# A change to a kernel

A Trainium2 kernel in raw Bass. Each change is traced through the code before it is run; then its result is given, and at the end why.

## The inputs

The reference program's inputs, by name, type and shape:

~~~text
x: float32 [4, 128, 64, 64]
L0_conv_Wq: float32 [128, 128]
L0_conv_bq: float32 [128]
L0_conv_Wk: float32 [128, 128]
L0_conv_bk: float32 [128]
L0_conv_Wv: float32 [128, 128]
L0_conv_bv: float32 [128]
L0_conv_Wo: float32 [128, 128]
L0_conv_bo: float32 [128]
L0_conv_gamma: float32 [128]
L0_conv_beta: float32 [128]
L1_conv_conv_spatial_w: float32 [128, 128, 3, 3]
L1_conv_conv_spatial_b: float32 [128]
L1_conv_conv_spectral_w: float32 [256, 256, 1, 1]
L1_conv_conv_spectral_b: float32 [256]
L1_conv_in_proj_w: float32 [512, 128]
L1_conv_conv1d_w: float32 [256, 1, 4]
L1_conv_conv1d_b: float32 [256]
L1_conv_x_proj_w: float32 [40, 256]
L1_conv_dt_proj_w: float32 [256, 8]
L1_conv_dt_proj_b: float32 [256]
L1_conv_A_log: float32 [256, 16]
L1_conv_D: float32 [256]
L1_conv_out_proj_w: float32 [128, 256]
~~~

## The kernel

This version passes the check below. Parts that the changes do not touch are left out, as marked.

~~~python
import numpy as np
import concourse.bass as bass
import concourse.mybir as mybir
from contextlib import ExitStack
F32, F32R = mybir.dt.float32, mybir.dt.float32r
ACT = mybir.ActivationFunctionType
ALU = mybir.AluOpType
AX = mybir.AxisListType
B, C, H, W = 4, 128, 64, 64
L = H * W
HEADS = 4
D = C // HEADS
SCALE = D ** -0.5
CH = 512
NCH = L // CH
NT = L // 128
PAIRS = NT // 2
QUADS = NT // 4
LN_EPS = 1e-5
LN_EXP = "natural_log_exp_and_others"
PARTS = 3 * D
SHIFT = PARTS + 2
def pipelined(e, n, depth, emit):
    lead = depth - 1 + (depth - 1) % 2
    for step in range(lead):
        emit(step, step % 2, [s for s in range(depth) if 0 <= step - s < n])
    with e.Fori(lead // 2, n // 2) as k:
        for r in range(2):
            emit(k * 2 + r, r, list(range(depth)))
    for step in range(n, n + depth - 1):
        emit(step, step % 2, [s for s in range(depth) if 0 <= step - s < n])
def clear(nc, sems):
    def part(e, n):
        for s in sems[n::4]:
            e.sem_clear(s)
    with nc.Block() as block:
        @block.vector
        def _(dve):
            part(dve, 0)
        @block.scalar
        def _(act):
            part(act, 1)
        @block.tensor
        def _(pe):
            part(pe, 2)
        @block.gpsimd
        def _(pool):
            part(pool, 3)
def layer0(nc, x, w, z_ext, nb=B):
    qk_split = nc.dram_tensor("qk_split", [2, 2, C, L], F32, kind="Internal").ap()
    with ExitStack() as ctx:
        def sb(name, shape, dt=F32):
            return ctx.enter_context(nc.sbuf_tensor(name, shape, dt))
        names = []
        def sem(name):
            s = ctx.enter_context(nc.semaphore(name))
            names.append(s)
            return s
        ps = ctx.enter_context(nc.psum_tensor("ps", [128, 8, CH], F32))
        w_sb = sb("w_sb", [C, 4, C])
# ... lines 61 to 80 left out
        def work(i):
            if i < 8:
                return exps[:, i // 2, CH * (i % 2):CH * (i % 2) + CH]
            i -= 8
            return split_buf[:, i // 4, i // 2 % 2, i % 2, :].bitcast(F32)
        loaded = sem("loaded")
        made = sem("made")
# ... lines 88 to 104 left out
            def _(pool):
                pool.memset(heads_out[:, 0, 0:W], 0.0).then_inc(zero_ready, 1)
                pool.memset(ones_d[:, :], 1.0)
                pool.memset(eps[:, :], LN_EPS)
                pool.memset(ones_c[:, :], 1.0 / C)
            @block.vector
            def _(dve):
                for buf in range(2):
                    nc.vector.memset(k_st[PARTS:128, buf, :].bitcast(F32), 1.0)
                dve.wait_ge(loaded, 16 * (12 + 2 * B))
                for r in range(0, 128, D):
                    nc.vector.tensor_copy(sel_o[r:r + D, :], id_sb[r:r + D, r:r + D])
# ... lines 117 to 123 left out
        def load_split(sp, head, i, c0, c1, done):
            for n, part in enumerate(((0, 1, 0), (0, 0, 1))[i]):
                sp.dma_start((q_st, k_st)[i][D * n:D * n + D, head % 2, c0 * CH:c1 * CH].bitcast(F32),
                             qk_split[i, part, D * head:D * head + D, c0 * CH:c1 * CH]).then_inc(done, 16)
        def project(b):
            with nc.Block() as block:
# ... lines 130 to 138 left out
                    def load(c, r):
                        sp.wait_ge(x_used, c + 1)
                        sp.dma_start(xc(r), x[b, :, bass.ts(c, CH)]).then_inc(x_in[r], 16)
                    def store(c, r):
                        sp.wait_ge(split_ready, c + 3)
                        for i in range(2):
                            for part in range(2):
                                sp.dma_start(qk_split[i, part, :, bass.ts(c, CH)], hilo(r, i, part).bitcast(F32)
                                             ).then_inc((st_even, st_odd)[r], 16)
# ... lines 148 to 162 left out
                def _(pe):
                    with pe.Fori(0, NCH // 4) as k:
                        for n in range(4):
# ... lines 166 to 169 left out
                            for i in range(2):
                                nc.tensor.matmul(ps[:, 3 * r + i, :], w_sb[:, i, :], xc(n),
                                                 start=True, stop=True).then_inc(q_proj, 1)
                            for j in range(CH // 128):
                                last = nc.tensor.matmul(ps[:, 3 * r + 2, 128 * j:128 * j + 128],
                                                        xc(n)[:, 128 * j:128 * j + 128], w_sb[:, 2, :],
                                                        start=True, stop=True)
                            last.then_inc(x_used, 1)
                @block.scalar
# ... lines 179 to 221 left out
        def attend(h, nxt):
            MAX_BANK, EXP_BANK, OUT_BANK, DEN_BANK = 0, 3, 6, 7
            buf, nbuf = (h or 0) % 2 if h is not None else None, nxt % 2 if nxt is not None else None
            def over_chunks(e, part, lead=None):
                if lead:
                    lead()
                with e.Fori(0, NCH // 2 - 1) as k:
                    for r in range(2):
                        part(k * 2 + r, r)
                for r in range(2):
                    part(NCH - 2 + r, r)
            def pair_sum(u):
                return split_buf[:, u // 4 % 2, u // 2 % 2, u % 2, :].bitcast(F32)
            def free_from(c, t):
                return c * NT + (t if t > 1 else t + 1)
            with nc.Block() as block:
                @block.sync
# ... lines 239 to 246 left out
                    def preload():
                        if h is not None:
                            sp.wait_ge(sexp_ready, NCH * NT)
                        for i in range(2):
                            load_split(sp, nxt + 1, i, 0, 1, first_loaded)
# ... lines 252 to 254 left out
                    def store_den(c):
                        sp.wait_ge(den_read, c + 2)
                        row = c * 16 + 4 * h
                        sp.dma_start(denom[row:row + 4, :], den_parts[::D, :]).then_inc(den_stored, 16)
# ... lines 259 to 275 left out
                def _(pe):
                    def max_tile(c, r, t):
                        if t and t % (CH // 128) == 0:
                            pe.wait_ge(q_piece[t // (CH // 128)], 48)
                        if t == 0 and r:
                            pe.wait_ge(k_rest, 48)
                        pe.wait_ge(smax_done, free_from(c, t))
                        nc.tensor.matmul(ps[:, MAX_BANK + t % 3, :], q_st[0:PARTS, nbuf, 128 * t:128 * t + 128],
                                         k_st[0:PARTS, nbuf, bass.ts(c, CH)], start=True, stop=True).then_inc(smax_ready, 1)
                    def exp_tile(c, t):
                        pe.wait_ge(exp_done, free_from(c, t))
                        nc.tensor.matmul(ps[:, EXP_BANK + t % 3, :], k_st[0:SHIFT, buf, 128 * t:128 * t + 128],
                                         q_st[0:SHIFT, buf, bass.ts(c, CH)], start=True, stop=True).then_inc(sexp_ready, 1)
                    def scores(c, r, v):
                        for t in range(4 * v, 4 * v + 4):
                            if nxt is not None:
                                max_tile(c, r, t)
                            if h is not None:
                                exp_tile(c, t)
                    def transpose_max():
                        pe.wait_ge(mneg_ready, 1)
                        nc.tensor.transpose(ps[0:NT, 0, 0:128], mneg[:, :], id_sb[:, :]).then_inc(mt_ready, 1)
# ... lines 298 to 317 left out
                    def part(c, r):
                        for v in range(QUADS):
                            if v + 1 < QUADS:
                                scores(c, r, v + 1)
                            elif not isinstance(c, int) or c + 1 < NCH:
                                scores(c + 1, 1 - r, 0)
                            if h is not None:
                                attn_v(c, r, v)
# ... lines 326 to 329 left out
                def _(act):
                    if h is None:
                        return
                    act.sem_inc(exp_done, 2)
                    act.sem_inc(out_read, 1)
                    def read_out(c):
                        act.wait_ge(av_done, c * PAIRS + PAIRS + 4)
                        nc.scalar.copy(heads_out[:, h, bass.ts(c, CH)], ps[:, OUT_BANK, :]).then_inc(out_read, 1)
                    def part(c, r):
                        for t in range(NT):
                            act.wait_ge(sexp_ready, c * NT + t + 1)
                            u, half = t // 2, t % 2
                            if half == 0:
                                act.wait_ge(av_done, c * PAIRS + u + 1)
                                act.wait_ge(summed, c * PAIRS + u + 5)
                            nc.scalar.activation(exps[:, u % 4, CH * half:CH * half + CH], ps[:, EXP_BANK + t % 3, :],
                                                 ACT.Exp, scale=SCALE).then_inc(exp_done, 1)
                            if t == 3 and (not isinstance(c, int) or c > 0):
                                read_out(c - 1)
# ... lines 349 to 355 left out
                def _(pool):
                    if h is None:
                        return
                    pool.sem_inc(av_done, 4)
                    pool.sem_inc(summed, 8)
                    pool.sem_inc(sum_used, 8)
                    with pool.Fori(0, NCH) as c:
                        for u in range(PAIRS):
                            pool.wait_ge(exp_done, c * NT + 2 * u + 4)
                            pool.wait_ge(sum_used, c * PAIRS + u + 1)
                            pool.tensor_tensor(pair_sum(u), exps[:, u % 4, 0:CH], exps[:, u % 4, CH:2 * CH], ALU.add).then_inc(summed, 1)
                @block.vector
                def _(dve):
# ... lines 369 to 372 left out
                    def read_den(c):
                        dve.wait_ge(sum_used, c * PAIRS + PAIRS + 8)
                        dve.wait_ge(den_stored, c * 16 + 16)
                        nc.vector.tensor_copy(den_parts[:, :], ps[:, DEN_BANK, :]).then_inc(den_read, 1)
                    def part(c, r):
                        for t in range(NT):
                            if nxt is not None:
                                dve.wait_ge(smax_ready, c * NT + t + 1)
                                nc.vector.tensor_reduce(mpart[:, c, t:t + 1], ps[:, MAX_BANK + t % 3, :], AX.X, ALU.max).then_inc(smax_done, 1)
                            if t == 3 and h is not None and (not isinstance(c, int) or c > 0):
                                read_den(c - 1)
# ... lines 384 to 388 left out
                    if nxt is not None:
                        dve.wait_ge(smax_done, NCH * NT + 2)
                        nc.vector.tensor_reduce(mneg[:, :], mpart[:, :, :].rearrange("p c t -> p t c"), AX.X, ALU.max,
                                                negate=True).then_inc(mneg_ready, 1)
                        dve.wait_ge(mt_ready, 1)
                        nc.vector.tensor_copy(mrow[:, 0, :], ps[0:NT, 0, 0:128]).then_inc(mrow_hi, 1)
# ... lines 395 to 399 left out
        def take_v():
            with nc.Block() as block:
                @block.vector
                def _(dve):
                    nc.vector.tensor_copy(v_cur[:, :, :, :], v_next[:, :, :, :])
# ... lines 405 to 410 left out
        def finish(b):
            X_IN, RECIP, NORMED, Y, CENTRED, SQUARE, RSTD = range(7)
            buf = lambda what, r: work(2 * what + r)
            Z, SCALED = range(2)
            with nc.Block() as block:
                @block.sync
                def _(sp):
                    sp.sem_inc(y_ready, 2)
                    with sp.Fori(0, NCH // 2) as k:
                        for r in range(2):
                            c = k * 2 + r
                            sp.wait_ge(y_ready, c + 1)
                            sp.dma_start(buf(X_IN, r), x[b, :, bass.ts(c, CH)]).then_inc((x_even, x_odd)[r], 16)
                    for i in range(2):
                        sp.wait_ge(z_ready, (NCH // 2, NCH)[i])
                        sp.dma_start(z_ext[b, :, W + i * L // 2:W + (i + 1) * L // 2], heads_out[:, Z, i * L // 2:(i + 1) * L // 2]
                                     ).then_inc(z_stored, 16)
                    sp.wait_ge(z_stored, 32)
                @block.tensor
                def _(pe):
                    for step in range(NCH + 3):
                        c = step
                        if c < NCH:
                            if c:
                                pe.wait_ge(log_d, c)
                            nc.tensor.matmul(ps[:, 1, :], sel_d[:, c, :], denom[:, :], start=True, stop=True).then_inc(d_ready, 1)
                            pe.wait_ge(normed, c + 2)
                            for h in range(HEADS):
                                ins = nc.tensor.matmul(ps[D * h:D * h + D, 0, :], sel_o[:, :],
                                                       heads_out[:, h, c * CH:c * CH + CH], start=True, stop=True)
                            ins.then_inc(o_ready, 1)
                        c, r = step - 1, (step - 1) % 2
                        if 0 <= c < NCH:
                            pe.wait_ge(normed, c + 3)
                            pe.wait_ge(y_ready, c + 1)
                            nc.tensor.matmul(ps[:, 2 + r, :], w_sb[:, 3, :], buf(NORMED, r), start=True, stop=True).then_inc(wo_ready, 1)
                        c, r = step - 2, step % 2
                        if 0 <= c < NCH:
                            pe.wait_ge(y_ready, c + 3)
                            pe.wait_ge(centred, c + 1)
                            nc.tensor.matmul(ps[:, 4 + r, :], ones_c[:, :], buf(Y, r), start=True, stop=True).then_inc(mean_ready, 1)
                        c, r = step - 3, (step - 3) % 2
                        if 0 <= c < NCH:
                            pe.wait_ge(squared, c + 1)
                            pe.wait_ge(rstd_ready, c + 1)
                            nc.tensor.matmul(ps[:, 6 + r, :], ones_c[:, :], buf(SQUARE, r), start=True, stop=True).then_inc(var_ready, 1)
                @block.scalar
                def _(act):
                    act.sem_inc(rstd_ready, 2)
                    nc.scalar.preload_act_table_set(LN_EXP)
                    def emit(step, par, stages):
                        if 0 in stages:
                            c, r = step, par
                            act.wait_ge(d_ready, c + 1)
                            act.wait_ge(normed, c + 1)
                            nc.scalar.activation(buf(RECIP, r), ps[:, 1, :], ACT.Ln).then_inc(log_d, 1)
                            act.wait_ge(log_d, c + 1)
                            nc.scalar.activation(buf(RECIP, r), buf(RECIP, r), ACT.Exp, scale=-1.0).then_inc(recip_d, 1)
                        if 2 in stages:
                            c, r = step - 2, par
                            act.wait_ge(centred, c + 3)
                            nc.scalar.activation(buf(SQUARE, r), buf(CENTRED, r), ACT.Square).then_inc(squared, 1)
                        if 3 in stages:
                            c, r = step - 3, (par - 3) % 2
                            act.wait_ge(var_ready, c + 1)
                            act.wait_ge(scaled, c + 1)
                            nc.scalar.activation(buf(RSTD, r), ps[:, 6 + r, :], ACT.Ln, bias=eps[:, 0:1]).then_inc(log_v, 1)
                            act.wait_ge(log_v, c + 1)
                            nc.scalar.activation(buf(RSTD, r), buf(RSTD, r), ACT.Exp, scale=-0.5).then_inc(rstd_ready, 1)
                        if 4 in stages:
                            c = step - 4
                            act.wait_ge(scaled, c + 3)
                            nc.scalar.activation(heads_out[:, Z, bass.ts(c, CH)], heads_out[:, SCALED, bass.ts(c, CH)], ACT.Identity,
                                                 bias=bias[:, 4:5], scale=bias[:, 3:4]).then_inc(z_ready, 1)
                    pipelined(act, NCH, 5, emit)
                @block.vector
                def _(dve):
# ... lines 488 to 490 left out
                    def emit(step, par, stages):
                        if 0 in stages:
                            c, r = step, par
                            dve.wait_ge(o_ready, c + 1)
                            dve.wait_ge(recip_d, c + 1)
                            nc.vector.tensor_tensor(buf(NORMED, r), ps[:, 0, :], buf(RECIP, r), ALU.mult).then_inc(normed, 1)
                        if 1 in stages:
                            c, r = step - 1, (par - 1) % 2
                            dve.wait_ge((x_even, x_odd)[r], (c - r) * 8 + 16)
                            dve.wait_ge(wo_ready, c + 1)
                            nc.vector.scalar_tensor_tensor(buf(Y, r), ps[:, 2 + r, :], bias[:, 2:3], buf(X_IN, r), ALU.add, ALU.add
                                                           ).then_inc(y_ready, 1)
                        if 2 in stages:
                            c, r = step - 2, par
                            dve.wait_ge(mean_ready, c + 1)
                            dve.wait_ge(scaled, c + 1)
                            nc.vector.tensor_tensor(buf(CENTRED, r), buf(Y, r), ps[:, 4 + r, :], ALU.subtract).then_inc(centred, 1)
                        if 3 in stages:
                            c, r = step - 3, (par - 3) % 2
                            dve.wait_ge(rstd_ready, c + 3)
                            nc.vector.tensor_tensor(heads_out[:, SCALED, bass.ts(c, CH)], buf(CENTRED, r), buf(RSTD, r), ALU.mult
                                                    ).then_inc(scaled, 1)
                    pipelined(dve, NCH, 4, emit)
            clear(nc, finish_sems)
        def batch(b, last):
            take_v()
            for h in range(HEADS):
                if h == HEADS - 1:
                    if not last:
                        project(b + 1)
                    attend(h, None if last else 0)
                else:
                    attend(h, h + 1)
            finish(b)
        project(0)
        attend(None, 0)
        if nb > 1:
            with nc.Fori(0, nb - 1) as b:
                batch(b, False)
        batch(nb - 1, True)
def denominators():
    m = np.zeros((128, NCH, HEADS, D), np.float32)
    for c in range(NCH):
        for h in range(HEADS):
            m[16 * c + 4 * h:16 * c + 4 * h + 4, c, h] = 1
    return m.reshape(128, NCH, 128)
ST = 16
GC = 128 // ST
INNER = 2 * C
LC = 512
STEPS = L // LC
ROWS = LC // W
HALO = (ROWS + 2) * W
GROUPS = INNER // GC
RANK = 8
def layer1(nc, z_ext, w, out, nb=B):
    NIT = nb * STEPS
    with ExitStack() as ctx:
        def sb(name, shape, dt=F32):
            return ctx.enter_context(nc.sbuf_tensor(name, shape, dt))
        names = []
        def sem(name):
            s = ctx.enter_context(nc.semaphore(name))
            names.append(s)
            return s
        ps = ctx.enter_context(nc.psum_tensor("ps1", [128, 8, CH], F32))
        DT_BANK, U_BANK, Y_BANK, O_BANK, ITEM_BANK = 0, 2, 4, 5, 6
        win = sb("win", [C, 2 * INNER])
        wtap = sb("wtap", [C, 4, INNER])
        wxd = sb("wxd", [128, 2, 128])
        wdt = sb("wdt", [128, INNER])
        sel_b = sb("sel_b", [128, 128])
        sel_c = sb("sel_c", [128, 128])
        sel_g = sb("sel_g", [128, 8, 128], F32R)
        sel_y = sb("sel_y", [128, 4, 32])
        wconv = sb("wconv", [C, 9, C])
        wspec = sb("wspec", [C, 4, C])
        wmix = sb("wmix", [C, 4, C])
        hilb = sb("hilb", [128, 128])
        wout = sb("wout", [128, 2, C])
        cols = sb("cols", [128, 9])
        a_neg = sb("a_neg", [128, GROUPS])
        carry = sb("carry", [128, STEPS + 1, GROUPS])
        row0 = sb("row0", [128, STEPS, W])
        hil0 = sb("hil0", [128, W])
        za = sb("za", [128, 2, HALO])
        zp = sb("zp", [128, 2, ROWS + 2, W + 2])
        zj = sb("zj", [128, 2, LC])
        xs = sb("xs", [128, 2, 2, LC])
        gz = sb("gz", [128, 2, 2, LC])
        s_dt = sb("s_dt", [128, 2, 4, LC], F32R)
        s_u = sb("s_u", [128, 2, 4, LC], F32R)
        b_rep = sb("b_rep", [128, 2, LC])
        c_rep = sb("c_rep", [128, 2, LC])
        g_t = sb("g_t", [128, 2, LC])
        o_sb = sb("o_sb", [128, 2, LC])
        stage_j = sb("stage_j", [128, ROWS, W])
        edt = sb("edt", [128, 2, LC])
        dt = sb("dt", [128, 2, LC])
        ux = sb("ux", [128, 2, LC])
        xd = sb("xd", [128, LC])
        yt = sb("yt", [128, 2, LC])
        NDA, NBU, NHH, NHC = 8, 4, 8, 8
        d_a = sb("d_a", [128, NDA, LC])
        b_u = sb("b_u", [128, NBU, LC])
        hh = sb("hh", [128, NHH, LC])
        hc = sb("hc", [128, NHC, LC])
        loaded, mixed, a_exp, carry_zero, row_zero, halved = [sem(n) for n in (
            "loaded1", "mixed", "a_exp", "carry_zero", "row_zero", "halved")]
        NLOAD = 15 * 16
        with nc.Block() as block:
            @block.sync
            def _(sp):
                for dst, src in (
                        (win[:, :], w["win"]), (xs[:, :, :, :].rearrange("p a b c -> p (a b c)")[:, 0:4 * INNER],
                                                w["taps"].rearrange("(o k) e -> o (k e)", o=1).to_broadcast([C, 4 * INNER])),
                        (wxd[:, :, :], w["wxd"]), (wdt[:, :], w["wdt"]), (sel_b[:, :], w["sel_b"]), (sel_c[:, :], w["sel_c"]),
                        (hh[:, 0:2, :].rearrange("p a b -> p (a b)"), w["sel_g"]), (sel_y[:, :, :], w["sel_y"]),
                        (wconv[:, :, :], w["wconv"]), (wspec[:, :, :], w["wspec"]), (hilb[:, :], w["hilb"]),
                        (hil0[:, :], w["hil0"].to_broadcast([128, W])), (wout[:, :, :], w["wout"]), (cols[:, :], w["cols"]),
                        (a_neg[:, :], w["a_log"])):
                    sp.dma_start(dst, src).then_inc(loaded, 16)
                sp.wait_ge(loaded, NLOAD)
            @block.gpsimd
            def _(pool):
                pool.memset(zp[:, :, :, :], 0.0)
                pool.memset(carry[:, :, :], 0.0)
                pool.memset(row0[:, :, :], 0.0).then_inc(row_zero, 1)
            @block.scalar
            def _(act):
                act.wait_ge(loaded, NLOAD)
                nc.scalar.activation(a_neg[:, :], a_neg[:, :], ACT.Exp).then_inc(a_exp, 1)
                act.wait_ge(a_exp, 1)
                nc.scalar.mul(a_neg[:, :], a_neg[:, :], -1.0)
            @block.vector
            def _(dve):
                dve.wait_ge(loaded, NLOAD)
                nc.vector.tensor_copy(sel_g[:, :, :].rearrange("p a b -> p (a b)"), hh[:, 0:2, :].rearrange("p a b -> p (a b)"))
                nc.vector.tensor_tensor(wtap[:, :, :],
                                        xs[:, :, :, :].rearrange("p a b c -> p (a b c)")[:, 0:4 * INNER].rearrange("p (k e) -> p k e", k=4),
                                        win[:, 0:INNER].rearrange("p (o e) -> p o e", o=1).to_broadcast([C, 4, INNER]), ALU.mult)
                RR, RI, IR, II = range(4)
                nc.vector.tensor_tensor(wmix[:, 0, :], wspec[:, RR, :], wspec[:, II, :], ALU.add)
                nc.vector.tensor_tensor(wmix[:, 1, :], wspec[:, RR, :], wspec[:, II, :], ALU.subtract)
                nc.vector.tensor_tensor(wmix[:, 2, :], wspec[:, IR, :], wspec[:, RI, :], ALU.subtract)
                nc.vector.tensor_tensor(wmix[:, 3, :], wspec[:, IR, :], wspec[:, RI, :], ALU.add).then_inc(mixed, 1)
                dve.wait_ge(mixed, 1)
                nc.vector.tensor_scalar_mul(wmix[:, :, :], wmix[:, :, :], 0.5).then_inc(halved, 1)
                dve.wait_ge(row_zero, 1)
                nc.vector.tensor_scalar(row0[:, 0, :], hil0[:, :], cols[:, 8:9], None, ALU.mult).then_inc(halved, 1)
                dve.wait_ge(halved, 2)
                nc.vector.tensor_tensor(wconv[:, 4, :], wconv[:, 4, :], wmix[:, 0, :], ALU.add)
                nc.vector.tensor_tensor(row0[:, 0, 0:1], row0[:, 0, 0:1], cols[:, 7:8], ALU.add)
        clear(nc, names)
        (z_in, flipped, item, item_read, sp_log, dt_sum, u_prod, hi_ready, lo_ready,
         dt_rep, u_rep, da_ready, bu_ready, scanned, kept, hc_ready, y_done, y_added, gated, z_used, o_ready, o_copied,
         o_full, o_even, o_odd) = [sem(x) for x in (
             "z_in", "flipped", "item", "item_read", "sp_log", "dt_sum", "u_prod",
             "hi_ready", "lo_ready", "dt_rep", "u_rep", "da_ready", "bu_ready", "scanned", "kept", "hc_ready", "y_done",
             "y_added", "gated", "z_used", "o_ready", "o_copied", "o_full", "o_even", "o_odd")]
        XS, XD, DT, BI, CI, GATE, GI, NITEM = 0, 2, 3, 5, 6, 7, 9, 10
        G = GROUPS
        LEAD = 4
        def ge(e, s, value):
            if not isinstance(value, int) or value > 0:
                e.wait_ge(s, value)
        def column(g):
            half, jj, i = g // 16, g // 4 % 4, g % 4
            return 2 * half + i // 2, jj + 4 * (i % 2)
        def steps(e, prepare, emit, tail):
            for g in range(G):
                prepare(0, 0, g)
            for it in range(2):
                emit(it, it)
            with e.Fori(1, NIT // 2) as k:
                for r in range(2):
                    emit(k * 2 + r, r)
            tail()
        with nc.Block() as block:
            @block.sync
            def _(sp):
                def load(j, p):
                    jw = j if isinstance(j, int) else j % NIT
                    b, lc = jw // STEPS, jw % STEPS
                    ge(sp, z_used, j - 1)
                    ge(sp, flipped, 2 * j)
                    sp.dma_start(za[:, p, :], z_ext[b, :, bass.ds(lc * LC, HALO)]).then_inc(z_in, 16)
                    sp.dma_start(zp[:, p, :, 1:W + 1], z_ext[b, :, bass.ds(lc * LC, HALO)].rearrange("c (h w) -> c h w", w=W)).then_inc(z_in, 16)
                    last = (STEPS - 1 - lc) * LC + W
                    sp.dma_start(stage_j[:, 0:ROWS - 1, :], z_ext[b, :, bass.ds(last + W, LC - W)].rearrange("c (h w) -> c h w", w=W)).then_inc(z_in, 16)
                    sp.dma_start(stage_j[:, ROWS - 1, :], z_ext[b, :, bass.ds((STEPS - lc) % STEPS * LC + W, W)]).then_inc(z_in, 16)
                def store(j, p):
                    b, lc = j // STEPS, j % STEPS
                    sp.wait_ge(o_full, j + 1)
                    sp.dma_start(out[b, :, bass.ds(lc * LC, LC)], o_sb[:, p, :]).then_inc((o_even, o_odd)[p], 16)
                load(0, 0)
                load(1, 1)
                load(2, 0)
                with sp.Fori(1, NIT // 2) as k:
                    store(k * 2 - 2, 0)
                    load(k * 2 + 1, 1)
                    store(k * 2 - 1, 1)
                    load(k * 2 + 2, 0)
                store(NIT - 2, 0)
                store(NIT - 1, 1)
                sp.wait_ge(o_even, 16 * (NIT // 2))
                sp.wait_ge(o_odd, 16 * (NIT // 2))
                sp.wait_ge(z_in, 64 * (NIT + 1))
            @block.tensor
            def _(pe):
                def bank(n):
                    return ps[:, ITEM_BANK + n % 2, :]
                def begin(j, n):
                    ge(pe, item_read, j * NITEM + n - 1)
                def prepare(j, p, g):
                    if 1 <= g <= 7:
                        if g == 1:
                            pe.wait_ge(z_in, j * 64 + 64)
                        for n in (g - 1,) if g < 7 else (6, 7):
                            h, k = n // 4, n % 4
                            if k == 0:
                                begin(j, XS + h)
                            ins = nc.tensor.matmul(bank(XS + h), wtap[:, k, 128 * h:128 * h + 128],
                                                   za[:, p, W - 3 + k:W - 3 + k + LC], start=(k == 0), stop=(k == 3))
                            if k == 3:
                                ins.then_inc(item, 1)
                    elif g in (11, 12):
                        i = g - 11
                        if i == 0:
                            begin(j, XD)
                            pe.wait_ge(item_read, j * NITEM + XS + 2)
                        ins = nc.tensor.matmul(bank(XD), wxd[:, i, :], xs[:, p, i, :], start=(i == 0), stop=(i == 1))
                        if i == 1:
                            ins.then_inc(item, 1)
                    elif g in (15, 16):
                        n = DT + g - 15
                        begin(j, n)
                        pe.wait_ge(item_read, j * NITEM + XD + 1)
                        nc.tensor.matmul(bank(n), wdt[:, 128 * (g - 15):128 * (g - 15) + 128], xd[:, :], start=True, stop=True
                                         ).then_inc(item, 1)
                    elif g in (19, 20):
                        n = BI + g - 19
                        begin(j, n)
                        nc.tensor.matmul(bank(n), (sel_b, sel_c)[g - 19][:, :], xd[:, :], start=True, stop=True).then_inc(item, 1)
                    elif g in (22, 23):
                        n, h = GATE + g - 22, g - 22
                        begin(j, n)
                        nc.tensor.matmul(bank(n), win[:, INNER + 128 * h:INNER + 128 * h + 128], za[:, p, W:W + LC],
                                         start=True, stop=True).then_inc(item, 1)
                    elif g == 29:
                        begin(j, GI)
                        pe.wait_ge(flipped, j * 2 + 2)
                        for i in range(LC // 128):
                            o = bank(GI)[:, 128 * i:128 * i + 128]
                            nc.tensor.matmul(o, za[:, p, W + 128 * i:W + 128 * i + 128], wmix[:, 2, :], start=True, stop=False)
                            ins = nc.tensor.matmul(o, zj[:, p, 128 * i:128 * i + 128], wmix[:, 3, :], start=False, stop=True)
                        ins.then_inc(item, 1)
                def fill(it, p, n):
                    o = ps[:, O_BANK, :]
                    if n < 9:
                        if n == 0:
                            ge(pe, o_copied, it)
                        dy, dx = n // 3, n % 3
                        nc.tensor.matmul(o.rearrange("p (a b) -> p a b", b=W), wconv[:, n, :], zp[:, p, dy:dy + ROWS, dx:dx + W],
                                         start=(n == 0), stop=False)
                    else:
                        nc.tensor.matmul(o, wmix[:, 1, :], zj[:, p, :], start=False, stop=False).then_inc(z_used, 1)
                def fill_g(it, p):
                    for i in range(LC // 128):
                        nc.tensor.matmul(ps[:, O_BANK, 128 * i:128 * i + 128], g_t[:, p, 128 * i:128 * i + 128], hilb[:, :],
                                         start=False, stop=False)
                def sum_states(it, n):
                    pe.wait_ge(hc_ready, it * G + 4 * n + 4)
                    if n % 4 == 0:
                        ge(pe, y_added, it * 2 + n // 4)
                    for i in range(4):
                        ins = nc.tensor.matmul(ps[32 * i:32 * i + 32, Y_BANK, :], sel_y[:, n % 4, :], hc[:, (4 * n + i) % NHC, :],
                                               start=(n % 4 == 0), stop=(n % 4 == 3))
                    ins.then_inc(y_done, 1)
                def out_proj(it, i):
                    if i == 0:
                        pe.wait_ge(gated, it * 2 + 2)
                    ins = nc.tensor.matmul(ps[:, O_BANK, :], wout[:, i, :], yt[:, i, :], start=False, stop=(i == 1))
                    if i == 1:
                        ins.then_inc(o_ready, 1)
                def repeat_dt(it, p, g):
                    s, j = column(g)
                    if g == 0:
                        pe.wait_ge(lo_ready, it * 4 + 2)
                    ge(pe, da_ready, it * G + g - 1)
                    nc.tensor.matmul(ps[:, DT_BANK + g % 2, :], sel_g[:, j, :], s_dt[:, p, s, :], start=True, stop=True).then_inc(dt_rep, 1)
                def repeat_u(it, p, g):
                    s, j = column(g)
                    if g == 0:
                        pe.wait_ge(lo_ready, it * 4 + 4)
                    ge(pe, bu_ready, it * G + g - 1)
                    nc.tensor.matmul(ps[:, U_BANK + g % 2, :], sel_g[:, j, :], s_u[:, p, s, :], start=True, stop=True).then_inc(u_rep, 1)
                FILLS = (18, 21, 21, 24, 24, 25, 26, 27, 27, 28)
                def emit(it, p):
                    for g in range(G):
                        if isinstance(it, int) and it == g == 0:
                            for d in range(LEAD):
                                repeat_dt(it, p, d)
                        repeat_u(it, p, g)
                        prepare(it + 1, 1 - p, g)
                        if g in (0, 4) and not (isinstance(it, int) and it == 0):
                            sum_states(it - 1, 6 + g // 4)
                        if g in (13, 14) and not (isinstance(it, int) and it == 0):
                            out_proj(it - 1, g - 13)
                        for n in range(10):
                            if FILLS[n] == g:
                                fill(it, p, n)
                        if g == 30:
                            fill_g(it, p)
                        if g >= 8 and g % 4 == 0:
                            sum_states(it, g // 4 - 2)
                        if g + LEAD < G:
                            repeat_dt(it, p, g + LEAD)
                        else:
                            repeat_dt(it + 1, 1 - p, g + LEAD - G)
                def tail():
                    sum_states(NIT - 1, 6)
                    sum_states(NIT - 1, 7)
                    for i in range(2):
                        out_proj(NIT - 1, i)
                steps(pe, prepare, emit, tail)
            @block.scalar
            def _(act):
                def take(j, n):
                    act.wait_ge(item, j * NITEM + n + 1)
                    return ps[:, ITEM_BANK + n % 2, :]
                def silus(dst, j, n, bias):
                    for h in range(2):
                        nc.scalar.activation(dst[:, h, :], take(j, n + h), ACT.Silu, bias=bias(h)).then_inc(item_read, 1)
                    nc.scalar.preload_act_table_set(LN_EXP)
                def high(j, p, stack, src, part):
                    a = slice(64 * part, 64 * part + 64)
                    nc.scalar.copy(stack[a, p, part::2, :], src[a, :, :]).then_inc(hi_ready, 1)
                def prepare(j, p, g):
                    if g == 3:
                        act.wait_ge(z_in, j * 64 + 64)
                        zf = zj[:, p, :].rearrange("p (h w) -> p h w", w=W)
                        nc.scalar.copy(zf[:, :, 0:1], stage_j[:, ::-1, 0:1]).then_inc(flipped, 1)
                        nc.scalar.copy(zf[:, :, 1:W], stage_j[:, ::-1, W - 1:0:-1]).then_inc(flipped, 1)
                    elif g == 10:
                        ge(act, y_added, j * 2 - 2)
                        silus(xs[:, p, :, :], j, XS, lambda h: cols[:, h:h + 1])
                    elif g == 15:
                        nc.scalar.copy(xd[:, :], take(j, XD)).then_inc(item_read, 1)
                    elif g in (19, 20):
                        h = g - 19
                        if h == 0:
                            ge(act, lo_ready, j * 4)
                        nc.scalar.activation(dt[:, h, :], take(j, DT + h), ACT.Relu, bias=cols[:, 2 + h:3 + h])
                        nc.scalar.activation(edt[:, h, :], take(j, DT + h), ACT.Abs, bias=cols[:, 2 + h:3 + h]).then_inc(item_read, 1)
                    elif g == 21:
                        act.wait_ge(item_read, j * NITEM + DT + 2)
                        nc.scalar.activation(edt[:, :, :], edt[:, :, :], ACT.Exp, scale=-1.0).then_inc(sp_log, 1)
                    elif g == 22:
                        act.wait_ge(sp_log, j * 2 + 1)
                        nc.scalar.activation(edt[:, :, :], edt[:, :, :], ACT.Ln, bias=1.0).then_inc(sp_log, 1)
                    elif g in (23, 24):
                        nc.scalar.copy((b_rep, c_rep)[g - 23][:, p, :], take(j, BI + g - 23)).then_inc(item_read, 1)
                    elif g in (25, 26):
                        act.wait_ge(dt_sum, j + 1)
                        high(j, p, s_dt, dt, g - 25)
                    elif g in (27, 28):
                        act.wait_ge(u_prod, j + 1)
                        high(j, p, s_u, ux, g - 27)
                    elif g == 29:
                        ge(act, gated, j * 2 - 2)
                        silus(gz[:, p, :, :], j, GATE, lambda h: 0.0)
                    elif g == 31:
                        nc.scalar.copy(g_t[:, p, :], take(j, GI)).then_inc(item_read, 1)
                KEEP = 6
                def last_state(it, p, g):
                    act.wait_ge(scanned, it * G + g + 1)
                    s, j = column(g)
                    nc.scalar.copy(carry[:, it % STEPS + 1, s * 8 + j:s * 8 + j + 1],
                                   hh[:, g % NHH, LC - 1:LC]).then_inc(kept, 1)
                def decay(it, g):
                    s, j = column(g)
                    act.wait_ge(dt_rep, it * G + g + 1)
                    ge(act, scanned, it * G + g - NDA + 1)
                    nc.scalar.activation(d_a[:, g % NDA, :], ps[:, DT_BANK + g % 2, :], ACT.Exp,
                                         scale=a_neg[:, s * 8 + j:s * 8 + j + 1]).then_inc(da_ready, 1)
                def emit(it, p):
                    for g in range(G):
                        decay(it, g)
                        if g >= KEEP:
                            last_state(it, p, g - KEEP)
                        elif not (isinstance(it, int) and it == 0):
                            last_state(it - 1, 1 - p, G + g - KEEP)
                        prepare(it + 1, 1 - p, g)
                        if g == 17 and not (isinstance(it, int) and it == 0):
                            output(it - 1, 1 - p)
                def output(it, p):
                    act.wait_ge(o_ready, it + 1)
                    if not (isinstance(it, int) and it < 2):
                        act.wait_ge((o_even, o_odd)[p], (it - p) * 8)
                    nc.scalar.activation(o_sb[:, p, :], ps[:, O_BANK, :], ACT.Identity, bias=cols[:, 6:7]).then_inc(o_copied, 1)
                def tail():
                    for g in range(LEAD - 2):
                        decay(NIT, g)
                    for g in range(G - KEEP, G):
                        last_state(NIT - 1, 1, g)
                    output(NIT - 1, 1)
                nc.scalar.preload_act_table_set(LN_EXP)
                steps(act, prepare, emit, tail)
            @block.vector
            def _(dve):
                def low(j, p, stack, src, part, n):
                    a, b = slice(64 * part, 64 * part + 64), slice(64 - 64 * part, 128 - 64 * part)
                    dve.wait_ge(hi_ready, j * 4 + 2 * n + part + 1)
                    nc.vector.tensor_tensor(stack[b, p, part::2, :], src[a, :, :], stack[a, p, part::2, :].bitcast(F32), ALU.subtract
                                            ).then_inc(lo_ready, 1)
                def prepare(j, p, g):
                    if g == 20:
                        dve.wait_ge(sp_log, j * 2 + 2)
                        nc.vector.tensor_tensor(dt[:, :, :], dt[:, :, :], edt[:, :, :], ALU.add).then_inc(dt_sum, 1)
                    elif g == 21:
                        dve.wait_ge(dt_sum, j + 1)
                        nc.vector.tensor_tensor(ux[:, :, :], dt[:, :, :], xs[:, p, :, :], ALU.mult).then_inc(u_prod, 1)
                    elif g in (25, 26):
                        low(j, p, s_dt, dt, g - 25, 0)
                    elif g in (27, 28):
                        low(j, p, s_u, ux, g - 27, 1)
                def add_skip(it, p, half):
                    dve.wait_ge(y_done, it * 8 + 4 * half + 4)
                    ge(dve, o_ready, it)
                    nc.vector.scalar_tensor_tensor(yt[:, half, :], xs[:, p, half, :], cols[:, 4 + half:5 + half], ps[:, Y_BANK, :],
                                                   ALU.mult, ALU.add).then_inc(y_added, 1)
                def add_row(it, p):
                    dve.wait_ge(o_copied, it + 1)
                    nc.vector.tensor_tensor(o_sb[:, p, 0:W], o_sb[:, p, 0:W], row0[:, it % STEPS, :], ALU.add).then_inc(o_full, 1)
                def times_b(it, p, g):
                    dve.wait_ge(u_rep, it * G + g + 1)
                    if g == 0:
                        dve.wait_ge(item_read, it * NITEM + BI + 1)
                    ge(dve, scanned, it * G + g - NBU + 1)
                    nc.vector.tensor_tensor(b_u[:, g % NBU, :], ps[:, U_BANK + g % 2, :], b_rep[:, p, :], ALU.mult).then_inc(bu_ready, 1)
                def emit(it, p):
                    times_b(it, p, 0)
                    for g in range(G):
                        if g + 1 < G:
                            times_b(it, p, g + 1)
                        s, j = column(g)
                        dve.wait_ge(bu_ready, it * G + g + 1)
                        dve.wait_ge(da_ready, it * G + g + 1)
                        ge(dve, hc_ready, it * G + g - NHH + 1)
                        ge(dve, kept, it * G + g - NHH + 1)
                        nc.vector.tensor_tensor_scan(hh[:, g % NHH, :], d_a[:, g % NDA, :], b_u[:, g % NBU, :],
                                                     carry[:, it % STEPS, s * 8 + j:s * 8 + j + 1], ALU.mult, ALU.add).then_inc(scanned, 1)
                        prepare(it + 1, 1 - p, g)
                        if g == 21:
                            add_skip(it, p, 0)
                        if not (isinstance(it, int) and it == 0):
                            if g == 5:
                                add_skip(it - 1, 1 - p, 1)
                            if g == 16:
                                add_row(it - 1, 1 - p)
                def tail():
                    add_skip(NIT - 1, 1, 1)
                    add_row(NIT - 1, 1)
                steps(dve, prepare, emit, tail)
            @block.gpsimd
            def _(pool):
                def gate(it, p, half):
                    pool.wait_ge(y_added, it * 2 + half + 1)
                    pool.tensor_tensor(yt[:, half, :], yt[:, half, :], gz[:, p, half, :], ALU.mult).then_inc(gated, 1)
                def emit(it, p):
                    for g in range(G):
                        pool.wait_ge(scanned, it * G + g + 1)
                        if g == 0:
                            pool.wait_ge(item_read, it * NITEM + CI + 1)
                        ge(pool, y_done, it * 8 + (g - NHC) // 4 + 1)
                        pool.tensor_tensor(hc[:, g % NHC, :], hh[:, g % NHH, :], c_rep[:, p, :], ALU.mult).then_inc(hc_ready, 1)
                        if g == 22:
                            gate(it, p, 0)
                        if g == 6 and not (isinstance(it, int) and it == 0):
                            gate(it - 1, 1 - p, 1)
                def tail():
                    gate(NIT - 1, 1, 1)
                steps(pool, lambda j, p, g: None, emit, tail)
        clear(nc, names)
def hilbert():
    s = np.zeros(W)
    s[1:W // 2], s[W // 2 + 1:] = 1, -1
    return np.real(np.fft.ifft(1j * s[:, None] * np.fft.fft(np.eye(W), axis=0), axis=0))
def host(i):
    f = np.float32
    c = np.ascontiguousarray
    w = {}
    w["win"] = c(i["L1_conv_in_proj_w"].T)
    w["taps"] = c(i["L1_conv_conv1d_w"][:, 0, :].T)
    xp = i["L1_conv_x_proj_w"]
# ... lines 987 to 998 left out
    for j in range(8):
        for h in range(2):
            m[64 * h + 8 * j + p // ST, j, p] = 1
    w["sel_g"] = m.reshape(128, 1024)
    m = np.zeros((128, 4, 32), f)
    for j in range(4):
# ... lines 1005 to 1016 left out
    w["a_log"] = c(i["L1_conv_A_log"].reshape(GROUPS, 128).T)
    return w
def build(nc, x, l0, w, out):
    z_ext = nc.dram_tensor("z_ext", [B, C, L + 2 * W], F32, kind="Internal").ap()
    layer0(nc, x, l0, z_ext)
    layer1(nc, z_ext, w, out)
def kernel(**inputs):
# ... lines 1024 to 1034 left out
    aps = {n: nc.dram_tensor(n, v.shape, mybir.dt.from_np(v.dtype), kind="ExternalInput").ap() for n, v in arrays.items()}
    out = nc.dram_tensor("out", (B, C, L), F32, kind="ExternalOutput").ap()
    build(nc, aps["in_x"], {n: aps["in_" + n] for n in l0}, {n: aps["in_" + n] for n in w}, out)
    r = run_bass_kernel_spmd(nc, [arrays], core_ids=[0])
    return r.results[0]["out"].reshape(B, C, H, W)
~~~

## The check

Each version is built for the chip and then run in the instruction-level simulator with its race detector on. The run must end, and the outputs must be finite and agree with the reference within bounds. A version can fail by a data race, a semaphore race, a deadlock, NaN or inf, wrong values, a read of memory that it has not written, or a refusal by the build. The simulator fills memory that was never written with NaN and refuses most reads of bytes that still belong to an earlier tile. The race detector takes semaphore waits and drains, with what follows from them, as order. Queue order serves between TensorE's matmuls and transposes, except in the row-tile case below; on another engine it does not order a compute instruction's write after an earlier compute instruction's read, whatever the distance. It also counts as data races, when nothing orders them, two engines on one PSUM bank and 32-partition quadrant, reads included; two matmuls from different row tiles of one tiling mode into one bank and quadrant; and two Pool instructions in which different Q7 cores both read or both write the same 16 partitions, the cores being counted from each operand's start partition. A wait on an engine's compute instruction covers its earlier compute instructions. Most reads of SBUF or PSUM bytes last written under another tensor's name are refused, padding included.

## Change 1, to the kernel above

~~~diff
--- before.py
+++ after.py
@@ -554,7 +554,8 @@
             names.append(s)
             return s
         ps = ctx.enter_context(nc.psum_tensor("ps1", [128, 8, CH], F32))
-        DT_BANK, U_BANK, Y_BANK, O_BANK, ITEM_BANK = 0, 2, 4, 5, 6
+        DT_BANK, U_BANK, Y_BANK, O_BANK, ITEM_BANK = 0, 3, 4, 5, 6
+        ND = 3
         win = sb("win", [C, 2 * INNER])
         wtap = sb("wtap", [C, 4, INNER])
         wxd = sb("wxd", [128, 2, 128])
@@ -590,8 +591,7 @@
         ux = sb("ux", [128, 2, LC])
         xd = sb("xd", [128, LC])
         yt = sb("yt", [128, 2, LC])
-        NDA, NBU, NHH, NHC = 8, 4, 8, 8
-        d_a = sb("d_a", [128, NDA, LC])
+        NBU, NHH, NHC = 4, 8, 8
         b_u = sb("b_u", [128, NBU, LC])
         hh = sb("hh", [128, NHH, LC])
         hc = sb("hc", [128, NHC, LC])
@@ -650,13 +650,16 @@
              "y_added", "gated", "z_used", "o_ready", "o_copied", "o_full", "o_even", "o_odd")]
         XS, XD, DT, BI, CI, GATE, GI, NITEM = 0, 2, 3, 5, 6, 7, 9, 10
         G = GROUPS
-        LEAD = 4
+        LEAD = 2
         def ge(e, s, value):
             if not isinstance(value, int) or value > 0:
                 e.wait_ge(s, value)
         def column(g):
             half, jj, i = g // 16, g // 4 % 4, g % 4
             return 2 * half + i // 2, jj + 4 * (i % 2)
+        def decay_bank_free(it, g):
+            before = g - ND if g >= ND else max(k for k in range(G) if k % ND == g % ND) - G
+            return it * G + before + 1
         def steps(e, prepare, emit, tail):
             for g in range(G):
                 prepare(0, 0, g)
@@ -777,14 +780,14 @@
                     s, j = column(g)
                     if g == 0:
                         pe.wait_ge(lo_ready, it * 4 + 2)
-                    ge(pe, da_ready, it * G + g - 1)
-                    nc.tensor.matmul(ps[:, DT_BANK + g % 2, :], sel_g[:, j, :], s_dt[:, p, s, :], start=True, stop=True).then_inc(dt_rep, 1)
+                    ge(pe, scanned, decay_bank_free(it, g))
+                    nc.tensor.matmul(ps[:, DT_BANK + g % ND, :], sel_g[:, j, :], s_dt[:, p, s, :], start=True, stop=True).then_inc(dt_rep, 1)
                 def repeat_u(it, p, g):
                     s, j = column(g)
                     if g == 0:
                         pe.wait_ge(lo_ready, it * 4 + 4)
-                    ge(pe, bu_ready, it * G + g - 1)
-                    nc.tensor.matmul(ps[:, U_BANK + g % 2, :], sel_g[:, j, :], s_u[:, p, s, :], start=True, stop=True).then_inc(u_rep, 1)
+                    ge(pe, bu_ready, it * G + g)
+                    nc.tensor.matmul(ps[:, U_BANK, :], sel_g[:, j, :], s_u[:, p, s, :], start=True, stop=True).then_inc(u_rep, 1)
                 FILLS = (18, 21, 21, 24, 24, 25, 26, 27, 27, 28)
                 def emit(it, p):
                     for g in range(G):
@@ -871,8 +874,8 @@
                 def decay(it, g):
                     s, j = column(g)
                     act.wait_ge(dt_rep, it * G + g + 1)
-                    ge(act, scanned, it * G + g - NDA + 1)
-                    nc.scalar.activation(d_a[:, g % NDA, :], ps[:, DT_BANK + g % 2, :], ACT.Exp,
+                    da = ps[:, DT_BANK + g % ND, :]
+                    nc.scalar.activation(da, da, ACT.Exp,
                                          scale=a_neg[:, s * 8 + j:s * 8 + j + 1]).then_inc(da_ready, 1)
                 def emit(it, p):
                     for g in range(G):
@@ -928,7 +931,7 @@
                     if g == 0:
                         dve.wait_ge(item_read, it * NITEM + BI + 1)
                     ge(dve, scanned, it * G + g - NBU + 1)
-                    nc.vector.tensor_tensor(b_u[:, g % NBU, :], ps[:, U_BANK + g % 2, :], b_rep[:, p, :], ALU.mult).then_inc(bu_ready, 1)
+                    nc.vector.tensor_tensor(b_u[:, g % NBU, :], ps[:, U_BANK, :], b_rep[:, p, :], ALU.mult).then_inc(bu_ready, 1)
                 def emit(it, p):
                     times_b(it, p, 0)
                     for g in range(G):
@@ -939,7 +942,7 @@
                         dve.wait_ge(da_ready, it * G + g + 1)
                         ge(dve, hc_ready, it * G + g - NHH + 1)
                         ge(dve, kept, it * G + g - NHH + 1)
-                        nc.vector.tensor_tensor_scan(hh[:, g % NHH, :], d_a[:, g % NDA, :], b_u[:, g % NBU, :],
+                        nc.vector.tensor_tensor_scan(hh[:, g % NHH, :], ps[:, DT_BANK + g % ND, :], b_u[:, g % NBU, :],
                                                      carry[:, it % STEPS, s * 8 + j:s * 8 + j + 1], ALU.mult, ALU.add).then_inc(scanned, 1)
                         prepare(it + 1, 1 - p, g)
                         if g == 21:
~~~

### Trace

1. The hunks, in the diff's order.
 - Constants: `U_BANK` goes from 2 to 3 and `ND = 3` is added. The dt matmuls own PSUM banks 0, 1, 2; u owns bank 3 alone; Y 4, O 5 and items 6, 7 are unchanged.
 - SBUF: `d_a` and `NDA` go (8 × 2 KiB per partition freed).
 - `LEAD` goes from 4 to 2. New `decay_bank_free(it, g)` yields a `scanned` count.
 - `repeat_dt`: its wait moves from `da_ready` to `scanned`, its bank to `g % ND`. `repeat_u`: bank 3 only, wait `bu_ready, it * G + g`.
 - `decay`: Exp in place in the dt bank, and its `scanned` wait goes.
 - `times_b` reads bank 3.
 - The scan reads its decay from `ps[:, DT_BANK + g % ND, :]`.

2. Operand legality. The scan's tensor inputs are now one PSUM operand and `b_u` in SBUF, with `carry` as a pointer scalar. The Trainium skill's PSUM page allows VectorE at most one tensor input from PSUM, pointer scalars not counted, so this is within the rule. `decay` reads and writes PSUM on ScalarE in fp32, a 4-byte dtype, which that page permits. `times_b` still has one PSUM input. Each changed matmul's output is 512 fp32, one bank. Banks 0 to 7 have no overlap between names. No SBUF growth occurs.

3. Bank 3, single-buffered. `repeat_u(g)` waits `bu_ready >= it*32 + g`. After `times_b(it, g-1)` the count is exactly it*32 + g. For it=0, g=0 the value is 0 and is skipped; g=1 waits 1; for it=1, g=0 it waits 32, the last product of it=0. `times_b(g)` waits `u_rep >= it*32+g+1`. PE write and DVE read of bank 3 alternate, ordered both ways. Closed.

4. Dt bank ownership. `repeat_dt` → `dt_rep` → `decay` → `da_ready` → scan → `scanned` → next `repeat_dt`. In the scan, `dve.wait_ge(da_ready, it * G + g + 1)` stands before the read. The removed `da_ready` wait on PE is implied by `scanned`, since the scan itself waited for that Exp. Can ScalarE touch the bank while the scan reads? The next `decay` there needs the next `dt_rep`, which follows the scan. No bank collision is left unordered.

5. Does `decay_bank_free` name the right predecessor across the boundary? With G=32, 32 % 3 = 2, so the cycle restarts out of phase. g=0: the largest k with k%3==0 is 30, before = -2, value it*32 - 1. g=1: k=31, before = -1, value it*32. g=2: k=29, before = -3, value it*32 - 2. Scan 30 of the previous iteration brings the count to it*32 - 1, so g=0 is right for bank 0; g=1 and g=2 match scans 31 and 29. For it=0 the values are -1, 0 and -2, all skipped by `ge`. Memory order is correct. The distance, however, is 2 at g=0 and g=1 instead of 3.

6. First trips for progress. PE at it=0, g=0 issues `repeat_dt` 0 and 1, `repeat_u(0)`, then `repeat_dt(0,2)` with no wait. At g=1: `repeat_u(1)` waits bu 1, then `repeat_dt(0,3)` waits scanned 1. DVE order is `times_b(0)`, `times_b(1)`, scan 0, `times_b(2)`, scan 1. Scan 0 needs u_rep 2, already issued at g=1. Good. A middle trip, g=10: `repeat_u(10)`, then `repeat_dt(12)` waits `scanned >= 10`, scan 9. DVE reaches scan 9 after `times_b(10)`, which needs u_rep 11, just issued. It closes, with no slack: the wait is always for scan g-1, while scan g would need `repeat_u(g+1)`.

7. Other cross-engine waits with the shorter lead, in the crowded stretch. ScalarE at step g needs dt_rep g+1, issued by PE at g-2. PE at g=22 waits `begin(j, GATE)`, item_read j*10+6, which is ScalarE's BI copy at step 23; `decay(23)` needs dt 23, issued at PE g=21. PE at g=23 waits the CI copy at step 24; dt 24 came at g=22. PE at g=29 waits GI's begin, count j*10+8, the first GATE read at ScalarE step 29; dt 29 came at g=27. DVE at g=20 waits `sp_log` from ScalarE step 22; dt 22 came at PE g=20 after scan 19, which precedes DVE's `prepare` at 20. DVE at 25 to 28 waits `hi_ready` from ScalarE steps 25 to 28, whose dt matmuls came at PE 23 to 26 after scans 22 to 25. At g=21 `add_skip` waits y_done 4, from `sum_states(it, 3)` at PE g=20, which needs 16 products in hc, all from scans below 16. These all proceed.

8. The last trips of it=0, where step 5 found distance 2. PE at g=30: `repeat_u(0,30)`, `fill_g`, then since 30+2 is not below 32, `repeat_dt(it + 1, 1 - p, g + LEAD - G)` is `repeat_dt(1, 1, 0)`. It waits `lo_ready >= 6`: four from the prologue and two from DVE g=25, 26, so met. Then it waits `scanned >= decay_bank_free(1, 0)` = 32 - 2 + 1 = 31, scan 30 included.

9. Can scan 30 run? DVE's loop at g=30 begins with `if g + 1 < G: times_b(it, g + 1)`, 31 < 32, so `times_b(0, 31)` stands ahead of scan 30. It waits `u_rep >= 32`. The increment to 32 comes only from `repeat_u(0, p, 31)`, which PE issues at g=31, behind the blocked `repeat_dt(1, 1, 0)`. The waits sit in each engine's own instruction stream, so neither is passed over.

10. Is there another source? `scanned` is raised only by the scan and `u_rep` only by `repeat_u`; no `sem_inc` on either is printed in layer1, whose body is printed whole. `scanned` stays at 30 and `u_rep` at 31. PE waits for DVE's scan 30; DVE waits for PE's u matmul 31. A cycle, on every schedule. With the old code, PE's waits there were for `da_ready`, which needs no later u matmul.

11. Ends, briefly. Had it passed, `tail` on ScalarE loops `range(LEAD - 2)`, now empty, and the two surplus dt matmuls at the end would simply go unread. `project`, `attn_v` and `clear` belong to parts left untouched; the partly omitted lines do not bear on this cycle.

12. Weighing: memory order, bank order and operand rules came out sound in steps 2 to 5, and no race was found before the block. The certain fault is the circular wait at it=0, g=30 of layer1, caused by 32 not being a multiple of 3: PE needs scan 30 before it issues u 31, while DVE needs u 31 before scan 30. The forecast is a deadlock.

Verdict before the run: it deadlocks (chance of passing: 3 in 100).

### Result

The version deadlocked.

~~~text
DeadlockException: Deadlock detected!
simulate(): machine quiescent with 23 timeline(s) still parked — deadlock:
  core 0 I-23172: parked on SemWait { wait: SyncWait { sync_type: semaphore, id: 178, ant_name: Some("scanned"), wait_mode: sem_ge_imm, wait_value: Some(31), wait_reg: None }, receive_overhead_ns: 29 }
  core 0 I-24323: parked on SemWait { wait: SyncWait { sync_type: semaphore, id: 174, ant_name: Some("dt_rep"), wait_mode: sem_ge_imm, wait_value: Some(33), wait_reg: None }, receive_overhead_ns: 8 }
[cut]
~~~

## Trying a fix

Steps 8 to 10 found it. `scanned` 31 is TensorE's wait in `repeat_dt(1, 1, 0)`, ahead of `repeat_u(0, p, 31)`; `dt_rep` 33 is ScalarE's `decay(1, 0)` behind it. The message is cut before VectorE's wait. Both next-iteration dt matmuls must follow u matmul 31.

~~~diff
--- before.py
+++ after.py
@@ -810,6 +810,7 @@
                         if g + LEAD < G:
                             repeat_dt(it, p, g + LEAD)
-                        else:
-                            repeat_dt(it + 1, 1 - p, g + LEAD - G)
+                        elif g == G - 1:
+                            for d in range(LEAD):
+                                repeat_dt(it + 1, 1 - p, d)
                 def tail():
                     sum_states(NIT - 1, 6)
~~~

At g=31 `repeat_u` 31 is issued first, so `times_b` 31 and scans 30 and 31 can run; only then do the dt matmuls need `scanned` 31 and 32. ScalarE needs them only at the next step 0. Counts and bank owners stay the same. The remaining risk is a fault past the block, in the in-place Exp or the scan's PSUM operand, which the first run hardly tested across iterations. Chance of passing: 88 in 100.

The patched version passed the check.

The pass confirms that the cycle at the wrap is gone and that the in-place Exp and the scan's PSUM operand hold in every iteration; the patched version was not run on a chip. The patch cures the fault with no added wait. Column 0 of the next iteration gives up one step of its lead. "`scanned` 31 is TensorE's wait" rests on the code: the message names no engine, and Pool's wait at g = 30 asks for 31 too.

## Why change 1 failed

A wait in an engine's stream holds all that follows it, so whatever its producer needs from that same stream has to be issued ahead of it. Three banks over 32 columns shorten the reuse distance to 2 at the wrap, and VectorE's product for g + 1 stands before scan g. The previous kernel waited there on `da_ready`, which needs no later u matmul. A chip would hang too; the Trainium skill's hang page names unsatisfiable semaphore waits as a cause.

The trace in hindsight. Steps 8 to 10 decided it, and they hold. Step 5's distances of 2 at g = 0 and g = 1 recount correctly, but step 6's "the wait is always for scan g-1" is false at the wrap: it holds from g = 1 to 29, while at g = 30 and 31 the failing version waits for scan g. The order claims of steps 3 and 4 were not run past the block in the failing version; the patched version keeps those waits and banks and passes. No deciding step rested on left-out lines.

To carry over. When a rotating buffer's free-wait moves to a later consumer, check at every step that whatever that consumer needs from the waiting queue, directly or through other engines, is issued ahead of the new wait. Where the buffer count does not divide the loop length, the reuse distance can be shorter at the wrap, so trace the wrap into the next iteration as well.
